# A change to a kernel

A Trainium2 kernel in raw Bass. Each change is traced through the code before it is run; then its result is given, and at the end why.

## The inputs

The reference program's inputs, by name, type and shape:

~~~text
L0_attn_x: float32 [8, 1024, 256]
L0_attn_Wq: float32 [256, 256]
L0_attn_Wk: float32 [256, 256]
L0_attn_Wv: float32 [256, 256]
L0_attn_Wo: float32 [256, 256]
L0_attn_Wa: float32 [256, 16]
L0_attn_ba: float32 [16]
L0_attn_Wb: float32 [256, 16]
L0_attn_bb: float32 [16]
L0_attn_Wgd: float32 [256, 128]
L0_attn_Wgu: float32 [128, 256]
L0_attn_rms_w: float32 [16, 16]
L0_attn_qcw: float32 [256, 4]
L0_attn_qcb: float32 [256]
L0_attn_kcw: float32 [256, 4]
L0_attn_kcb: float32 [256]
L0_attn_vcw: float32 [256, 4]
L0_attn_vcb: float32 [256]
L0_ffn_gate_w: float32 [256, 8]
L0_ffn_w1: float32 [8, 256, 512]
L0_ffn_b1: float32 [8, 512]
L0_ffn_ln1_g: float32 [8, 512]
L0_ffn_ln1_b: float32 [8, 512]
L0_ffn_w2: float32 [8, 512, 256]
L0_ffn_b2: float32 [8, 256]
L0_ffn_ln_g: float32 [256]
L0_ffn_ln_b: float32 [256]
~~~

## The kernel

This version passes the check below. Parts that the changes do not touch are left out, as marked.

~~~python
from contextlib import ExitStack
import concourse.bass as bass
from concourse import mybir
F32 = mybir.dt.float32
F16 = mybir.dt.float16
I32 = mybir.dt.int32
ALU = mybir.AluOpType
ACT = mybir.ActivationFunctionType
AX = mybir.AxisListType.X
P = 128
B, T, D = 8, 1024, 256
H, DH = 16, 16
E, HID = 8, 512
TB = 128
NB = T // TB
KC = D // P
MC = HID // P
TAPS = 4
HALO = TAPS - 1
GRP = 3 * KC
HB = B // 2
HT = HB * TB
NG = NB * B
NTOK = NG * P
ROWS = 512
TILES = 2 * NTOK // ROWS + E - 1
SLOTS = TILES * ROWS
XW = D + 1
BIG = 32768.0
RING = 4
UNITS = 2 * GRP + 2 + 2 + 4
STORED = UNITS - 2
GT = 8
NGT = TB // GT
STEP = 9
LN_EPS = 1e-5
RMS_EPS = 1e-6
NORM_MIN = 1e-12
HEAD_STEPS = 3 * 2 + 2 + 3 * 3 + 6
OUT_STEPS = 3
GROUP_STEPS = GT * STEP + OUT_STEPS
BLOCK_STEPS = 4 + 3 * 3
MAGIC = float(0x5F3759DF)
def bass_delta_moe(nc, x, wqkv, cw, wab, wgd, wgu, wo, gate, w1, w2, b2, rows, cols, out):
    ctx = ExitStack()
    with ctx:
        def sb(name, shape, dt=F32):
            return ctx.enter_context(nc.sbuf_tensor(name, shape, dt))
        def ps(name, shape, dt=F32):
            return ctx.enter_context(nc.psum_tensor(name, shape, dt))
        def sem(name):
            return ctx.enter_context(nc.semaphore(name))
        def dram(name, shape, dt=F32):
            return nc.dram_tensor(name, shape, dt, kind="Internal").ap()
# ... lines 55 to 60 left out
        xs_dram = dram("xs_scratch", (SLOTS, XW))
        ys_dram = dram("ys_scratch", (SLOTS, D))
        z_dram = dram("z_scratch", (NG, P, D))
        ecol_dram = dram("ecol_scratch", (E, P, 2 * MC))
# ... lines 65 to 75 left out
        CONSTS = (1.5, -1.0)
# ... lines 77 to 80 left out
        WPW = KC * TAPS * 3 * D
# ... lines 82 to 94 left out
        NCOL = cols.shape[1]
# ... lines 96 to 99 left out
        ECOL = 3 * MC
# ... lines 101 to 104 left out
        w_mean = sb("w_mean", [P, E * KC])
        x_in = sb("x_in", [P, RING, D])
        xn_row = sb("xn_row", [P, RING, D])
        xhl = sb("xhl", [P, RING, 2 * D], F16)
        junk = sb("junk", [P, 2, HID])
        stat = sb("stat", [P, RING, 6])
        rowpair = sb("rowpair", [P, RING, 2, XW])
        xT_flat = sb("xT", [P, 2 * 2 * KC * B * (HALO + TB)], F16)
        xT = xT_flat[:, :].rearrange("p (a h k b t) -> p a h k b t", a=2, h=2, k=KC, b=B)
# ... lines 114 to 133 left out
        posf = sb("posf", [P, 2, NG])
        posi = sb("posi", [P, 2, NG], I32)
        wsel = sb("wsel", [P, 2, NG])
        kq = sb("kq", [P, 2, 2, DH, TB])
# ... lines 138 to 151 left out
        cmp_flat = head_tmp[:, :, :].rearrange("p a b -> p (a b)").bitcast(F16)
        HG = NG // 2
        cmp_gt = cmp_flat[:, 0:HG * E * E].rearrange("p (b e f) -> p b e f", b=HG, e=E)
        cmp_eq = cmp_flat[:, HG * E * E:2 * HG * E * E].rearrange("p (b e f) -> p b e f", b=HG, e=E)
        ks = sb("ks", [P, DH])
        qs = sb("qs", [P, GT, DH])
        upd = sb("upd", [P, GT, DH])
        o_t1 = sb("o_t1", [P, GT, DH])
        o_t2 = sb("o_t2", [P, GT, DH])
        o_ms = sb("o_ms", [P, TB])
        o_r = sb("o_r", [P, TB])
        o_n = sb("o_n", [P, TB])
        W1W = 2 * 2 * KC * HID
        w1_sb = wp_flat[:, 0:W1W].rearrange("p (s h k c) -> p s h k c", s=2, h=2, k=KC)
        w2_sb = wp_flat[:, W1W:W1W + 2 * 2 * MC * D].bitcast(F32).rearrange("p (s m d) -> p s m d", s=2, m=MC)
        XTW = 2 * 2 * KC * ROWS
        xt_e = xT_flat[:, 0:XTW].rearrange("p (s k h r) -> p s k h r", s=2, k=KC, h=2)
        x_e = xT_flat[:, XTW:XTW + 2 * 2 * MC * XW].bitcast(F32).rearrange("p (s c w) -> p s c w", s=2, c=MC)
        x_e16 = xT_flat[:, XTW:XTW + 2 * 2 * MC * XW].rearrange("p (s c w) -> p s c w", s=2, c=MC)
        ecol_sb = sb("ecol_sb", [P, 2, 2, MC])
        brow1 = sb("brow1", [2, 2, HID], F16)
        brow2 = sb("brow2", [2, 2, D], F16)
        w_slot = sb("w_slot", [P, 2, MC])
        ssq = sb("ssq", [P, 8])
        svar = sb("svar", [P, 8])
        srstd = sb("srstd", [P, 8])
        t_sb = sb("t_sb", [P, 2, HID])
        act_sb = sb("act_sb", [P, 2, MC, 2 * P])
        y_sb = sb("y_sb", [P, 2, 2, D])
        fstat = sb("fstat", [P, RING, 6])
        s_sb = sb("s_sb", [P, 2, D])
        oT_v = wp_flat[:, 0:2 * KC * B * TB].bitcast(F32).rearrange("p (g b t) -> p g b t", g=KC, b=B)
        x_ps = ps("x_ps", [P, 2, 2, HT], F16)
        h_ps = ps("h_ps", [P, 2, HT])
        t_ps = ps("t_ps", [P, MC, 2 * P])
        y_ps = ps("y_ps", [P, 2, D])
        l_ps = ps("l_ps", [P, HT])
        def unit_ps(i):
            return h_ps[:, i, :] if i < 2 else t_ps[:, 2 * (i - 2):2 * (i - 1), :].rearrange("p a b -> p (a b)")
        xtr_ps = x_ps[:, :, 0, :].rearrange("p r (h k t) -> p r h k t", h=2, k=KC)
        so_ps = (y_ps[:, 0, :], l_ps[:, 0:D])
        names = """w_in w1_raw0 w1_raw1 w1_free w1_split w1_out const_ready wsplit setup_done
        b1_ps b1_ready b1_out b1_in brow_split brow_out zero_out dsetup
        x_in0 x_in1 x_in2 x_in3 xn_out0 xn_out1 xn_out2 xn_out3 xh_out0 xh_out1 xh_out2 xh_out3
        xsum xneg xctr xsq xstat xpow xn_ready xhi_ready xlo_ready halo_done tr_full tr_free lg_full lg_free
        u_full u_free gd_ready stage_out0 stage_out1 stage_out2 stage_out3
        heads_in head_step step block_step o_ready o_out
        gmax gexp dgate sel_ready pre_full ddisp pos_ready et_ready
        pair_in0 pair_in1 pair_in2 pair_in3 pair_w scat0 scat1 scat2 scat3
        xe_in0 xe_in1 w1_e0 w1_e1 w2_e0 w2_e1 x_tr x_ev wt_done h_full sq_done var_done r_done t_done t_tr g_done y_full y_ev y_out0 y_out1
        fx_in0 fx_in1 fx_in2 fx_in3 ga0 ga1 ga2 ga3 f_add f_acc fsum fneg fctr fsum2 fvar frstd z_norm fmul z_ready z_silu
        z_out0 z_out1 z_out2 z_out3
        og_in oT_in og_done s_full s_free ax_in0 ax_in1 ax_in2 ax_in3 a_mul res_done out0 out1 out2 out3""".split()
        s = {n: sem(n) for n in names}
        def ring(name, n=RING):
            return [s[f"{name}{i}"] for i in range(n)]
        x_in_s, xn_out_s, xh_out_s, stage_out_s = ring("x_in"), ring("xn_out"), ring("xh_out"), ring("stage_out")
        pair_in_s, scat_s, fx_in_s, ga_s = ring("pair_in"), ring("scat"), ring("fx_in"), ring("ga")
        z_out_s, ax_in_s, out_s = ring("z_out"), ring("ax_in"), ring("out")
        w1_raw_s, xe_in_s, w1_e_s, w2_e_s, y_out_s = ring("w1_raw", 2), ring("xe_in", 2), ring("w1_e", 2), ring("w2_e", 2), ring("y_out", 2)
        N_CONST = 13 + len(CONSTS)
        N_IN = 9
        N_STORE = NB * STORED
        def stage_index(tau, w):
            return tau * STORED + (w if w < 2 * GRP else w - 2)
        kq_flat = kq[:, :, :, :, :].rearrange("p a b d t -> p (a b d t)")
        taps_b = kq_flat[:, 0:TAPS * 3 * D].rearrange("p (k c) -> p k c", k=TAPS)
        wqkv_raw = kq_flat[:, TAPS * 3 * D:(TAPS + KC) * 3 * D].rearrange("p (k c) -> p k c", k=KC)
        pair_flat = rowpair[:, :, :, :].rearrange("p r a w -> p (r a w)")
        wtap = pair_flat[:, 0:3 * D]
        wgd_raw = pair_flat[:, 3 * D:3 * D + KC * P].rearrange("p (k c) -> p k c", k=KC)
        wab_raw = pair_flat[:, 3 * D + KC * P:3 * D + KC * P + KC * 2 * H].rearrange("p (k c) -> p k c", k=KC)
        brow32 = pair_flat[0:E, 1100:1100 + HID + D]
        y_flat = y_sb[:, :, :, :].rearrange("p a c d -> p (a c d)")
        brow16 = t_sb[:, :, :].rearrange("p a b -> p (a b)").bitcast(F16)[0:E, 0:2 * (HID + D)].rearrange("p (h c) -> p h c", h=2)
        w1_raw = y_flat.rearrange("p (s h) -> p s h", s=2)
        w1_ctr = s_sb[:, :, :].rearrange("p s d -> p (s d)")
        w1_parts = head_tmp[:, :, :].rearrange("p a b -> p (a b)").bitcast(F16)[:, 0:2 * KC * HID].rearrange(
            "p (h k c) -> p h k c", h=2, k=KC)
        zeros = act_sb[:, :, :, :].rearrange("p a m t -> p (a m t)")[:, 0:MC * XW].rearrange("p (c w) -> p c w", c=MC)
        block = ctx.enter_context(nc.Block())
        def tile_of(dram_, n):
            tau, b = n // B, n % B
            return dram_[b, tau * TB:(tau + 1) * TB, :]
        @block.sync
        def _(sp):
            sp.dma_start(cols_sb[:, :], cols).then_inc(s["w_in"], 16)
            sp.dma_start(rows_sb[:, :, :], rows.rearrange("(o r) d -> o r d", o=1).broadcast_to([P, 2, D])).then_inc(s["w_in"], 16)
            sp.dma_start(taps_b, cw.rearrange("(o k) c -> o k c", o=1).broadcast_to([P, TAPS, 3 * D])).then_inc(s["w_in"], 16)
            sp.dma_start(wqkv_raw, wqkv.rearrange("(k p) c -> p k c", p=P)).then_inc(s["w_in"], 16)
            sp.dma_start(wgd_raw, wgd.rearrange("(k p) c -> p k c", p=P)).then_inc(s["w_in"], 16)
            sp.dma_start(wab_raw, wab.rearrange("(k p) c -> p k c", p=P)).then_inc(s["w_in"], 16)
            sp.dma_start(wgu_sb[:, :], wgu).then_inc(s["w_in"], 16)
            sp.dma_start(wo_sb[:, :, :], wo.rearrange("(k p) c -> p k c", p=P)).then_inc(s["w_in"], 16)
            sp.dma_start(gate_sb[:, :, :], gate.rearrange("(k p) c -> p k c", p=P)).then_inc(s["w_in"], 16)
            for n in range(RING):
                sp.dma_start(x_in[:, n, :], tile_of(x, n)).then_inc(x_in_s[n], 16)
            sp.wait_ge(s["b1_ready"], 1)
            sp.dma_start(b1_dram.rearrange("e (m p) -> p (e m)", p=P), b1_ctr[:, :, :].rearrange("p e m -> p (e m)"),
                         allow_slow_non_contiguous=True).then_inc(s["b1_out"], 16)
            sp.dma_start(ecol_dram.rearrange("e p c -> p e c"),
# ... lines 253 to 264 left out
            def row_step(n):
                sl = n % RING
                sp.wait_ge(s["xn_ready"], n + 1)
                if n + RING < NG:
                    sp.dma_start(x_in[:, sl, :], tile_of(x, n + RING)).then_inc(x_in_s[sl], 16)
                sp.dma_start(xn_dram[n], xn_row[:, sl, :]).then_inc(xn_out_s[sl], 16)
                sp.wait_ge(s["xlo_ready"], n + 1)
                sp.dma_start(xh_dram[n], xhl[:, sl, :].bitcast(F32)).then_inc(xh_out_s[sl], 16)
            def unit_store(tau, w):
# ... lines 274 to 283 left out
                elif w < 2 * GRP + 4:
                    half = w - 2 * GRP - 2
                    for which in range(2):
                        dst = ab_dram[tau, which, half * HB:(half + 1) * HB, :, :]
                        sp.dma_start(dst.rearrange("b h t -> h b t"),
                                     src[which * H:(which + 1) * H, :].rearrange("p (b t) -> p b t", b=HB)).then_inc(done, 8 * 2)
                else:
                    half, g = (w - 2 * GRP - 4) // 2, w % 2
                    sp.dma_start(gate_dram[tau, g, :, half * HT:(half + 1) * HT], src).then_inc(done, 16)
            def stage_total(slot, upto):
                n = 0
                for i in range(slot, upto, RING):
                    w = i % STORED
                    n += 32 if 2 * GRP <= w < 2 * GRP + 2 else 16
                return n
            def load_heads(tau):
                par = tau % 2
                for sl in range(RING):
                    sp.wait_ge(stage_out_s[sl], stage_total(sl, (tau + 1) * STORED))
                if tau >= 2:
                    sp.wait_ge(s["o_out"], (tau - 1) * 16)
                for src, dst in ((1, kq[:, par, 0, :, :]), (0, kq[:, par, 1, :, :]), (2, bv[:, par, :, :])):
                    sp.dma_start(dst.rearrange("p d t -> p (d t)"),
                                 qkv_dram[tau, src].rearrange("b (h d) t -> (b h) (d t)", h=H)).then_inc(s["heads_in"], 16)
                for which, dst in ((0, decay[:, par, :]), (1, beta[:, par, :])):
                    sp.dma_start(dst, ab_dram[tau, which].rearrange("b h t -> (b h) t")).then_inc(s["heads_in"], 16)
            def store_o(tau):
                sp.wait_ge(s["o_ready"], tau + 1)
                sp.dma_start(o_dram[tau].rearrange("b (h j) t -> (b h) (j t)", h=H),
                             kq[:, tau % 2, 1, :, :].rearrange("p j t -> p (j t)")).then_inc(s["o_out"], 16)
# ... lines 314 to 317 left out
            for tau in range(NB):
                for w in range(UNITS):
                    unit_store(tau, w)
                    if tau + 1 < NB and 2 <= w < 2 + B:
                        row_step((tau + 1) * B + w - 2)
                    if tau == 0 and w == 4:
                        sp.wait_ge(s["brow_split"], 2)
                        sp.dma_start(brow_dram, brow16).then_inc(s["brow_out"], 16)
# ... lines 326 to 337 left out
            def pair_load(g):
                sl = g % RING
                if g >= RING:
                    sp.wait_ge(scat_s[sl], g // RING * 32)
                for a in range(2):
                    sp.dma_start(rowpair[:, sl, a, 0:D], xh_dram[g]).then_inc(pair_in_s[sl], 16)
            for g in range(RING):
                pair_load(g)
# ... lines 346 to 355 left out
            def load_rows(k):
                sl = k % 2
                if k >= 2:
                    sp.wait_ge(s["x_tr"], 2 * (k - 1))
                    sp.wait_ge(s["wt_done"], k - 1)
                sp.dma_start(x_e[:, sl, :, :], xs_dram.rearrange("(k c p) w -> k p c w", c=MC, p=P)[k]).then_inc(xe_in_s[sl], 16)
            def load_w1(k):
# ... lines 363 to 366 left out
                sp.dma_start(w1_sb[:, sl, :, :, :].rearrange("p h k c -> p (h k c)"),
                             w1_dram[bass.ds(e, 1)].rearrange("o p c -> (o p) c")).then_inc(w1_e_s[sl], 16)
                sp.dma_start(brow1[:, sl, :], brow_dram[bass.ds(e, 1), :, 0:HID].rearrange("o h c -> (o h) c")).then_inc(w1_e_s[sl], 16)
                if k >= 2:
                    sp.wait_ge(s["y_full"], 4 * (k - 1))
                sp.dma_start(ecol_sb[:, sl, :, :].rearrange("p n m -> p (n m)"),
                             ecol_dram[bass.ds(e, 1)].rearrange("o p c -> (o p) c")).then_inc(w2_e_s[sl], 16)
                sp.dma_start(w2_sb[:, sl, :, :],
                             w2[bass.ds(e, 1)].rearrange("o (m p) d -> p (o m) d", p=P)).then_inc(w2_e_s[sl], 16)
                sp.dma_start(brow2[:, sl, :], brow_dram[bass.ds(e, 1), :, HID:HID + D].rearrange("o h c -> (o h) c")).then_inc(w2_e_s[sl], 16)
            ys_view = ys_dram.rearrange("(u c p) d -> u p c d", c=2, p=P)
            def store_y(u):
                sp.wait_ge(s["y_ev"], 2 * u + 2)
                sp.dma_start(ys_view[u], y_sb[:, u % 2, :, :]).then_inc(y_out_s[u % 2], 16)
# ... lines 381 to 395 left out
            def xn_load(g):
                sl = g % RING
                if g >= RING:
                    sp.wait_ge(s["z_silu"], g - RING + 1)
                sp.dma_start(x_in[:, sl, :], xn_dram[g]).then_inc(fx_in_s[sl], 16)
            for g in range(RING):
                xn_load(g)
            for g in range(NG):
                sp.wait_ge(s["z_silu"], g + 1)
                sp.dma_start(z_dram[g], xhl[:, g % RING, :].bitcast(F32)).then_inc(z_out_s[g % RING], 16)
                if g + RING < NG:
# ... lines 407 to 409 left out
            def res_load(g):
                sl = g % RING
                if g >= RING:
                    sp.wait_ge(s["res_done"], g - RING + 1)
                sp.dma_start(x_in[:, sl, :], tile_of(x, g)).then_inc(ax_in_s[sl], 16)
                sp.dma_start(xn_row[:, sl, :], z_dram[g]).then_inc(ax_in_s[sl], 16)
            for g in range(RING):
                res_load(g)
            for tau in range(NB):
# ... lines 419 to 430 left out
                for b in range(B):
                    n = tau * B + b
                    sp.wait_ge(s["res_done"], n + 1)
                    sp.dma_start(tile_of(out, n), rowpair[:, n % RING, 0, 0:D]).then_inc(out_s[n % RING], 16)
                    if n + RING < NG:
                        res_load(n + RING)
# ... lines 437 to 439 left out
        def _(pe):
            def split3(out_, w_hi, w_lo, x_hi, x_lo, n, of):
                parts = ((w_hi, x_hi), (w_hi, x_lo), (w_lo, x_hi))
                for i, (a_, b_) in enumerate(parts):
                    last = nc.tensor.matmul(out_, a_, b_, start=(n == 0 and i == 0), stop=(n == of - 1 and i == 2))
                return last
            pe.wait_ge(s["const_ready"], N_CONST)
# ... lines 447 to 451 left out
            def transposes(n):
                sl = n % RING
                pe.wait_ge(s["xlo_ready"], n + 1)
                if n >= 2:
                    pe.wait_ge(s["tr_free"], n - 1)
                for h in range(2):
                    for k in range(KC):
                        last = nc.tensor.transpose(xtr_ps[:, n % 2, h, k, :], xhl[:, sl, h * D + k * P:h * D + (k + 1) * P], ident16[:, :])
                last.then_inc(s["tr_full"], 1)
            def xpart(tau, h, k, half):
                return xT[:, tau % 2, h, k, half * HB:(half + 1) * HB, HALO:]
            def unit(tau, w):
# ... lines 464 to 480 left out
                elif w < 2 * GRP + 4:
                    half = w - 2 * GRP - 2
                    for k in range(KC):
                        last = split3(o_[0:2 * H, :].rearrange("p (b t) -> p b t", b=HB), wab_hi[:, k, :], wab_lo[:, k, :],
                                      xpart(tau, 0, k, half), xpart(tau, 1, k, half), k, KC)
                else:
                    half, g = (w - 2 * GRP - 4) // 2, w % 2
                    pe.wait_ge(s["gd_ready"], tau * 2 + half + 1)
# ... lines 489 to 492 left out
            for tau in range(NB):
# ... lines 494 to 496 left out
                for b in range(B):
                    for k in range(KC):
                        xh, xl = xT[:, tau % 2, 0, k, b, HALO:], xT[:, tau % 2, 1, k, b, HALO:]
                        for i, (a_, b_) in enumerate(((xh, gate_hi), (xh, gate_lo), (xl, gate_hi), (xl, gate_lo))):
                            last = nc.tensor.matmul(l_ps[:, b * E:(b + 1) * E], a_, b_[:, k, :],
                                                    start=k == 0 and i == 0, stop=k == KC - 1 and i == 3)
                last.then_inc(s["lg_full"], 1)
                for w in range(UNITS):
                    unit(tau, w)
                    if tau + 1 < NB and 2 <= w < 2 + B:
                        transposes((tau + 1) * B + w - 2)
            pe.wait_ge(s["sel_ready"], 1)
# ... lines 509 to 513 left out
            def rows_in(k):
                sl = k % 2
                pe.wait_ge(xe_in_s[sl], 16 * (k // 2 + 1))
                for j in range(KC):
                    if k >= 1:
                        pe.wait_ge(s["x_ev"], 2 * (k - 1) + j + 1)
                    else:
                        pe.wait_ge(s["tr_free"], NG)
                    for h in range(2):
# ... lines 523 to 526 left out
            def hidden(u):
# ... lines 528 to 532 left out
                for c in range(2):
# ... lines 534 to 536 left out
                    for j in range(KC):
                        for i, (h, wh) in enumerate(((0, 0), (0, 1), (1, 0))):
                            nc.tensor.matmul(h_ps[:, c, :], xt_e[:, sl, j, h, r], w1_sb[:, sl, wh, j, :],
                                             start=j == 0 and i == 0, stop=False)
                    nc.tensor.matmul(h_ps[:, c, :], ones16[:, :], brow1[:, sl, :], start=False, stop=True).then_inc(s["h_full"], 1)
            def turn(u):
                if u >= 1:
                    pe.wait_ge(s["g_done"], MC * u)
                for c in range(2):
                    pe.wait_ge(s["t_done"], 2 * u + c + 1)
                    for m in range(MC):
                        last = nc.tensor.transpose(t_ps[:, m, c * P:(c + 1) * P], t_sb[:, c, m * P:(m + 1) * P], ident[:, :])
                        if c == 1:
                            last.then_inc(s["t_tr"], 1)
                        elif m == MC - 1:
                            last.then_inc(s["t_tr"], 1)
# ... lines 553 to 568 left out
            for u in range(2 * TILES):
# ... lines 570 to 572 left out
                expert_out(u)
                if u % 2 == 0 and u // 2 + 1 < TILES:
                    rows_in(u // 2 + 1)
            pe.wait_ge(s["y_ev"], 4 * TILES)
# ... lines 577 to 586 left out
        def _(act):
            A = nc.scalar.activation
            act.wait_ge(s["setup_done"], 1)
            act.wait_ge(s["b1_ready"], 1)
            def stats(n):
                sl = n % RING
                act.wait_ge(x_in_s[sl], (n // RING + 1) * 16)
                if n >= RING:
                    act.wait_ge(s["xn_ready"], n - RING + 1)
                A(junk[:, 0, 0:D], x_in[:, sl, :], ACT.Identity, accum_out=stat[:, sl, 0:1]).then_inc(s["xsum"], 1)
                act.wait_ge(s["xsum"], n + 1)
                A(stat[:, sl, 1:2], stat[:, sl, 0:1], ACT.Copy, scale=-1.0 / D).then_inc(s["xneg"], 1)
                act.wait_ge(s["xneg"], n + 1)
                A(x_in[:, sl, :], x_in[:, sl, :], ACT.Identity, bias=stat[:, sl, 1:2]).then_inc(s["xctr"], 1)
                act.wait_ge(s["xctr"], n + 1)
                A(junk[:, 0, 0:D], x_in[:, sl, :], ACT.Square, accum_out=stat[:, sl, 2:3]).then_inc(s["xsq"], 1)
                act.wait_ge(s["xsq"], n + 1)
                A(stat[:, sl, 3:4], stat[:, sl, 2:3], ACT.Copy, scale=1.0 / D, bias=LN_EPS).then_inc(s["xstat"], 1)
            def norm(n):
                sl = n % RING
                act.wait_ge(s["xpow"], n + 1)
                if n >= RING:
                    act.wait_ge(xn_out_s[sl], n // RING * 16)
                    act.wait_ge(xh_out_s[sl], n // RING * 16)
                    act.wait_ge(s["tr_full"], n - RING + 1)
                A(xn_row[:, sl, :], x_in[:, sl, :], ACT.Copy, scale=stat[:, sl, 4:5]).then_inc(s["xn_ready"], 1)
                act.wait_ge(s["xn_ready"], n + 1)
                A(xhl[:, sl, 0:D], xn_row[:, sl, :], ACT.Copy).then_inc(s["xhi_ready"], 1)
            def columns(n):
                tau, b = n // B, n % B
                act.wait_ge(s["tr_full"], n + 1)
                if tau >= 2 and b == 0:
                    act.wait_ge(s["u_full"], (tau - 1) * UNITS - 4)
                    act.wait_ge(s["halo_done"], tau)
                A(xT[:, tau % 2, :, :, b, HALO:].rearrange("p h k t -> p (h k) t"),
                  xtr_ps[:, n % 2, :, :, :].rearrange("p h k t -> p (h k) t"), ACT.Copy).then_inc(s["tr_free"], 1)
            def unit(tau, w):
# ... lines 624 to 640 left out
                elif w < 2 * GRP + 4:
                    A(stage[0:2 * H, st % RING, :], o_[0:2 * H, :], ACT.Sigmoid, bias=ab_b).then_inc(s["u_free"], 1)
                else:
                    A(stage[:, st % RING, :], o_, ACT.Sigmoid).then_inc(s["u_free"], 1)
            def stage_total(slot, upto):
                n = 0
                for i in range(slot, upto, RING):
                    w = i % STORED
                    n += 32 if 2 * GRP <= w < 2 * GRP + 2 else 16
                return n
            for n in range(B + 3):
# ... lines 652 to 674 left out
            def rows_ev(k):
                sl = k % 2
                act.wait_ge(xe_in_s[sl], 16 * (k // 2 + 1))
                if k >= 2:
                    act.wait_ge(s["y_ev"], 4 * (k - 1))
                A(w_slot[:, sl, :], x_e[:, sl, :, D:D + 1].rearrange("p c w -> p (c w)"), ACT.Copy).then_inc(s["wt_done"], 1)
                for j in range(KC):
                    act.wait_ge(s["x_tr"], 2 * k + j + 1)
                    if k >= 2:
                        act.wait_ge(s["h_full"], 4 * (k - 1))
                    A(xt_e[:, sl, j, :, :].rearrange("p h r -> p (h r)"), x_ps[:, j, :, :].rearrange("p h r -> p (h r)"),
                      ACT.Copy).then_inc(s["x_ev"], 1)
            def squares(u):
                for c in range(2):
                    q = 2 * u + c
                    act.wait_ge(s["h_full"], q + 1)
                    if q >= 8:
                        act.wait_ge(s["r_done"], q - 7)
                    A(junk[:, c, :], h_ps[:, c, :], ACT.Square, accum_out=ssq[:, q % 8:q % 8 + 1]).then_inc(s["sq_done"], 1)
                for c in range(2):
                    q = 2 * u + c
                    act.wait_ge(s["r_done"], q + 1)
                    if u >= 1:
                        act.wait_ge(s["t_tr"], 5 * u)
                    A(t_sb[:, c, :], h_ps[:, c, :], ACT.Copy, scale=srstd[:, q % 8:q % 8 + 1]).then_inc(s["t_done"], 1)
            def gelu(u):
                k = u // 2
                sl = k % 2
                if u % 2 == 0:
                    act.wait_ge(w2_e_s[sl], 48 * (k // 2 + 1))
                if u >= 2:
                    act.wait_ge(s["y_full"], 2 * (u - 1))
                for m in range(MC):
                    act.wait_ge(s["t_tr"], 5 * u + (m // 2) * 2 + 3)
                    A(act_sb[:, u % 2, m, :], t_ps[:, m, :], ACT.Gelu, bias=ecol_sb[:, sl, 1, m:m + 1],
                      scale=ecol_sb[:, sl, 0, m:m + 1]).then_inc(s["g_done"], 1)
            def out_ev(u):
                k, hf = u // 2, u % 2
                if u >= 2:
                    act.wait_ge(y_out_s[u % 2], 16 * (u // 2))
                for c in range(2):
                    act.wait_ge(s["y_full"], 2 * u + 2)
                    A(y_sb[:, u % 2, c, :], y_ps[:, c, :], ACT.Copy, scale=w_slot[:, k % 2, 2 * hf + c:2 * hf + c + 1]).then_inc(s["y_ev"], 1)
            act.wait_ge(s["zero_out"], TILES * 16)
            act.wait_ge(s["brow_out"], 16)
            act.wait_ge(s["w1_out"], 16 * (E + 1))
            act.wait_ge(s["pos_ready"], 1)
            rows_ev(0)
            squares(0)
            for u in range(2 * TILES):
                gelu(u)
                if u + 1 < 2 * TILES:
                    squares(u + 1)
                out_ev(u)
                if u % 2 == 0 and u // 2 + 1 < TILES:
                    rows_ev(u // 2 + 1)
            def fstats(g):
                sl = g % RING
                st = fstat[:, sl, :]
                act.wait_ge(s["f_acc"], g + 1)
                A(junk[:, 0, 0:D], x_in[:, sl, :], ACT.Identity, accum_out=st[:, 0:1]).then_inc(s["fsum"], 1)
                act.wait_ge(s["fsum"], g + 1)
                A(st[:, 1:2], st[:, 0:1], ACT.Copy, scale=-1.0 / D).then_inc(s["fneg"], 1)
                act.wait_ge(s["fneg"], g + 1)
                A(x_in[:, sl, :], x_in[:, sl, :], ACT.Identity, bias=st[:, 1:2]).then_inc(s["fctr"], 1)
                act.wait_ge(s["fctr"], g + 1)
                A(junk[:, 0, 0:D], x_in[:, sl, :], ACT.Square, accum_out=st[:, 2:3]).then_inc(s["fsum2"], 1)
                act.wait_ge(s["fsum2"], g + 1)
                A(st[:, 3:4], st[:, 2:3], ACT.Copy, scale=1.0 / D, bias=LN_EPS).then_inc(s["fvar"], 1)
            def fscale(g):
                sl = g % RING
                act.wait_ge(s["frstd"], g + 1)
                A(x_in[:, sl, :], x_in[:, sl, :], ACT.Copy, scale=fstat[:, sl, 4:5]).then_inc(s["z_norm"], 1)
            def fsilu(g):
                sl = g % RING
                act.wait_ge(s["z_ready"], g + 1)
                if g >= RING:
                    act.wait_ge(z_out_s[sl], g // RING * 16)
                A(xhl[:, sl, :].bitcast(F32), x_in[:, sl, :], ACT.Silu).then_inc(s["z_silu"], 1)
            for i in range(NG + 2):
                if i < NG:
                    fstats(i)
                if 1 <= i < NG + 1:
                    fscale(i - 1)
                if i >= 2:
                    fsilu(i - 2)
            for n in range(NG):
                act.wait_ge(s["s_full"], n + 1)
                if n >= 2:
                    act.wait_ge(s["a_mul"], n - 1)
                A(s_sb[:, n % 2, :], so_ps[n % 2], ACT.Copy).then_inc(s["s_free"], 1)
        @block.gpsimd
        def _(pool):
            G = nc.gpsimd
            G.memset(ident[:, :], 0.0).then_inc(s["const_ready"], 1)
            G.memset(tri[:, :], 1.0).then_inc(s["const_ready"], 1)
            G.memset(below[:, :, :], 1.0).then_inc(s["const_ready"], 1)
            G.memset(seg[:, :, :], 1.0).then_inc(s["const_ready"], 1)
            pool.wait_ge(s["const_ready"], 4)
            G.affine_select(out=ident[:, :], in_=ident[:, :], compare_op=ALU.not_equal, fill=1.0, base=0,
                            pattern=[[-1, P]], channel_multiplier=1).then_inc(s["const_ready"], 1)
            G.affine_select(out=tri[:, :], in_=tri[:, :], compare_op=ALU.is_gt, fill=0.0, base=0,
                            pattern=[[1, P]], channel_multiplier=-1).then_inc(s["const_ready"], 1)
            G.affine_select(out=below[:, :, :], in_=below[:, :, :], compare_op=ALU.is_gt, fill=0.0, base=0,
                            pattern=[[1, E], [-1, E]], channel_multiplier=0).then_inc(s["const_ready"], 1)
            G.memset(seg[:, :, 0:1], 0.0).then_inc(s["const_ready"], 1)
            G.memset(over_hid[:, :], 1.0 / HID).then_inc(s["const_ready"], 1)
            G.memset(ones[:, :], 1.0).then_inc(s["const_ready"], 1)
            G.memset(ones16[:, :], 1.0).then_inc(s["const_ready"], 1)
            G.memset(minus_half[:, :], -0.5).then_inc(s["const_ready"], 1)
# ... lines 785 to 790 left out
            def split(hi, lo, full):
                nonlocal n
                G.tensor_copy(hi, full).then_inc(s["wsplit"], 1)
                pool.wait_ge(s["wsplit"], n + 1)
                G.tensor_tensor(lo, full, hi, ALU.subtract).then_inc(s["wsplit"], 1)
                n += 2
# ... lines 797 to 806 left out
            for g in range(KC):
                G.tensor_scalar(wo_sb[:, g, :], wo_sb[:, g, :], rms_col[:, g:g + 1], None, ALU.mult).then_inc(s["wsplit"], 1)
                n += 1
            G.memset(xT[:, 1, :, :, :, TB:], 0.0).then_inc(s["wsplit"], 1)
# ... lines 811 to 820 left out
            def halo(tau):
                par = tau % 2
                if tau > 0:
                    pool.wait_ge(s["tr_free"], tau * B)
                if tau >= 2:
                    pool.wait_ge(s["u_full"], (tau - 1) * UNITS - 4)
                G.tensor_copy(xT[:, par, :, :, :, 0:HALO].rearrange("p h k b t -> p (h k b) t"),
                              xT[:, 1 - par, :, :, :, TB:].rearrange("p h k b t -> p (h k b) t")).then_inc(s["halo_done"], 1)
            def rstd_of(n):
                sl = n % RING
                pool.wait_ge(s["xstat"], n + 1)
                G.tensor_tensor(stat[:, sl, 4:5], stat[:, sl, 3:4], minus_half[:, 0:1], ALU.pow).then_inc(s["xpow"], 1)
            def low(n):
                sl = n % RING
                pool.wait_ge(s["xhi_ready"], n + 1)
                G.tensor_tensor(xhl[:, sl, D:2 * D], xn_row[:, sl, :], xhl[:, sl, 0:D], ALU.subtract).then_inc(s["xlo_ready"], 1)
            for tau in range(NB):
                if tau == 0:
                    halo(0)
                for b in range(B + 1):
                    if b < B:
                        rstd_of(tau * B + b)
                    if b >= 1:
                        low(tau * B + b - 1)
                if tau + 1 < NB:
                    halo(tau + 1)
                if tau == 0:
                    pool.wait_ge(s["b1_in"], 32)
                    G.tensor_copy(brow16[:, 0, :], brow32).then_inc(s["brow_split"], 1)
                    pool.wait_ge(s["brow_split"], 1)
                    G.tensor_tensor(brow16[:, 1, :], brow32, brow16[:, 0, :], ALU.subtract).then_inc(s["brow_split"], 1)
            pool.wait_ge(s["pos_ready"], 1)
            pool.wait_ge(s["zero_out"], TILES * 16)
            for g in range(NG):
                sl = g % RING
                if g >= RING:
                    pool.wait_ge(scat_s[sl], g // RING * 32)
                pool.wait_ge(pair_in_s[sl], 32 * (g // RING + 1))
                for a in range(2):
                    G.tensor_copy(rowpair[:, sl, a, D:D + 1], wsel[:, a, g:g + 1]).then_inc(s["pair_w"], 1)
                pool.wait_ge(s["pair_w"], 2 * g + 2)
                for a in range(2):
                    G.indirect_dma_start(xs_dram, bass.IndirectOffsetOnAxis(posi[:, a, g:g + 1], 0), rowpair[:, sl, a, :],
                                         None).then_inc(scat_s[sl], 16)
            for q in range(4 * TILES):
                c = slice(q % 8, q % 8 + 1)
                pool.wait_ge(s["sq_done"], q + 1)
                if q >= 8:
                    pool.wait_ge(s["t_done"], q - 7)
                G.tensor_scalar(svar[:, c], ssq[:, c], 1.0 / HID, LN_EPS, ALU.mult, ALU.add).then_inc(s["var_done"], 1)
                pool.wait_ge(s["var_done"], q + 1)
                G.tensor_tensor(srstd[:, c], svar[:, c], minus_half[:, 0:1], ALU.pow).then_inc(s["r_done"], 1)
            for q in range(2):
                pool.wait_ge(y_out_s[q], TILES * 16)
            def gather(g):
                sl = g % RING
                if g >= RING:
                    pool.wait_ge(s["f_acc"], g - RING + 1)
                for a in range(2):
                    G.indirect_dma_start(rowpair[:, sl, a, 0:D], None, ys_dram,
                                         bass.IndirectOffsetOnAxis(posi[:, a, g:g + 1], 0)).then_inc(ga_s[sl], 16)
            def add_up(g):
                sl = g % RING
                pool.wait_ge(ga_s[sl], 32 * (g // RING + 1))
                pool.wait_ge(fx_in_s[sl], 16 * (g // RING + 1))
                G.tensor_tensor(x_in[:, sl, :], x_in[:, sl, :], rowpair[:, sl, 0, 0:D], ALU.add).then_inc(s["f_add"], 1)
                pool.wait_ge(s["f_add"], g + 1)
                G.tensor_tensor(x_in[:, sl, :], x_in[:, sl, :], rowpair[:, sl, 1, 0:D], ALU.add).then_inc(s["f_acc"], 1)
            def frstd(g):
                sl = g % RING
                pool.wait_ge(s["fvar"], g + 1)
                G.tensor_tensor(fstat[:, sl, 4:5], fstat[:, sl, 3:4], minus_half[:, 0:1], ALU.pow).then_inc(s["frstd"], 1)
            def affine(g):
                sl = g % RING
                pool.wait_ge(s["z_norm"], g + 1)
                G.tensor_tensor(x_in[:, sl, :], x_in[:, sl, :], rows_sb[:, 0, :], ALU.mult).then_inc(s["fmul"], 1)
                pool.wait_ge(s["fmul"], g + 1)
                G.tensor_tensor(x_in[:, sl, :], x_in[:, sl, :], rows_sb[:, 1, :], ALU.add).then_inc(s["z_ready"], 1)
            for g in range(3):
                gather(g)
            add_up(0)
            for i in range(NG + 1):
                if i + 3 < NG:
                    gather(i + 3)
                if i + 1 < NG:
                    add_up(i + 1)
                if i < NG:
                    frstd(i)
                if i >= 1:
                    affine(i - 1)
            for n in range(NG):
                tau, b = n // B, n % B
                sl = n % RING
                if b == 0:
                    pool.wait_ge(s["og_in"], 16 * (tau + 1))
                    pool.wait_ge(s["oT_in"], 32 * (tau + 1))
                    for half in range(2):
                        r = slice(half * HT, (half + 1) * HT)
                        G.tensor_tensor(og[:, :, r], og[:, :, r],
                                        oT_v[:, :, half * HB:(half + 1) * HB, :].rearrange("p g b t -> p g (b t)"), ALU.mult).then_inc(s["og_done"], 1)
                pool.wait_ge(ax_in_s[sl], 32 * (n // RING + 1))
                pool.wait_ge(s["s_free"], n + 1)
                G.tensor_tensor(xn_row[:, sl, :], xn_row[:, sl, :], s_sb[:, n % 2, :], ALU.mult).then_inc(s["a_mul"], 1)
                pool.wait_ge(s["a_mul"], n + 1)
                if n >= RING:
                    pool.wait_ge(out_s[sl], n // RING * 16)
                G.tensor_tensor(rowpair[:, sl, 0, 0:D], xn_row[:, sl, :], x_in[:, sl, :], ALU.add).then_inc(s["res_done"], 1)
        @block.vector
        def _(dve):
            V = nc.vector
            d = [0]
            def setup(ins):
                ins.then_inc(s["dsetup"], 1)
                d[0] += 1
                dve.wait_ge(s["dsetup"], d[0])
            dve.wait_ge(s["w_in"], N_IN * 16)
            dve.wait_ge(s["b1_ps"], 1)
            setup(V.tensor_reduce(b1_mean[:, :], l_ps[:, 0:E * MC].rearrange("p (e m) -> p e m", m=MC), AX, ALU.add))
            V.tensor_tensor(b1_ctr[:, :, :], b1_col,
                            b1_mean[:, :].rearrange("p (e o) -> p e o", o=1).broadcast_to([P, E, MC]),
                            ALU.subtract).then_inc(s["b1_ready"], 1)
            for e in range(E):
                for k in range(KC):
                    c = e * KC + k
                    dve.wait_ge(w1_raw_s[k], (e + 1) * 16)
                    setup(V.tensor_reduce(w_mean[:, c:c + 1], w1_raw[:, k, :], AX, ALU.add))
                    setup(V.tensor_scalar(w_mean[:, c:c + 1], w_mean[:, c:c + 1], 1.0 / HID, None, ALU.mult))
                    V.tensor_scalar(w1_ctr, w1_raw[:, k, :], w_mean[:, c:c + 1], None, ALU.subtract).then_inc(s["w1_free"], 1)
                    dve.wait_ge(s["w1_free"], c + 1)
                    if e:
                        dve.wait_ge(s["w1_out"], (e + 1) * 16)
                    setup(V.tensor_copy(w1_parts[:, 0, k, :], w1_ctr))
                    if k == KC - 1:
                        V.tensor_tensor(w1_parts[:, 1, k, :], w1_ctr, w1_parts[:, 0, k, :], ALU.subtract).then_inc(s["w1_split"], 1)
                        dve.wait_ge(s["w1_split"], e + 1)
                    else:
                        setup(V.tensor_tensor(w1_parts[:, 1, k, :], w1_ctr, w1_parts[:, 0, k, :], ALU.subtract))
            setup(V.memset(state[:, 0, :, :], 0.0))
            dve.wait_ge(s["setup_done"], 1)
            dve.wait_ge(s["const_ready"], N_CONST)
            dve.wait_ge(s["w1_out"], (E + 1) * 16)
            def heads(tau, par):
# ... lines 963 to 965 left out
                def go(ins):
                    ins.then_inc(s["head_step"], 1)
                    n[0] += 1
                    dve.wait_ge(s["head_step"], hs + n[0])
                def dot(out_, a_, b_):
                    go(V.tensor_tensor(head_tmp[:, :, :], a_, b_, ALU.mult))
                    go(V.tensor_reduce(out_, head_tmp[:, :, :].rearrange("p d t -> p t d"), AX, ALU.add))
# ... lines 973 to 975 left out
                dot(c_qk[:, par, :], k_, q_)
                go(V.tensor_scalar(head_norm[:, :, :], head_norm[:, :, :], NORM_MIN, None, ALU.max))
                go(V.tensor_scalar(r_kq[:, :, :].bitcast(I32), head_norm[:, :, :].bitcast(I32), -0.5, MAGIC, ALU.mult, ALU.add))
                for _ in range(3):
# ... lines 980 to 992 left out
            def go(ins):
                ins.then_inc(s["dgate"], 1)
                gn[0] += 1
                dve.wait_ge(s["dgate"], gn[0])
            def last_of(ap, n):
                shape = list(ap.shape) + [n]
                return ap.rearrange("p a (b o) -> p a b o", o=1).broadcast_to(shape) if len(ap.shape) == 3 else \
                    ap.rearrange("p (a o) -> p a o", o=1).broadcast_to(shape)
            def gating(hf):
# ... lines 1002 to 1013 left out
                go(V.tensor_reduce(sl_, cmp_gt, AX, ALU.add))
                go(V.tensor_scalar(sl_, sl_, 1.5, None, ALU.is_lt))
                dve.wait_ge(s["gexp"], hf + 1)
                go(V.tensor_tensor(ex, sl_, ex, ALU.mult))
# ... lines 1018 to 1020 left out
            def flat(ap):
                return ap.rearrange("p a b -> p (a b)")
            def dispatch():
# ... lines 1024 to 1029 left out
                NT = NTOK // ROWS
# ... lines 1031 to 1039 left out
                go(V.tensor_reduce(etile_f[:, :], c3, AX, ALU.add))
                go(V.tensor_scalar(etile_f[:, :], etile_f[:, :], float(E - 1), None, ALU.min))
                V.tensor_copy(etile[:, :], etile_f[:, :]).then_inc(s["et_ready"], 1)
                go(V.tensor_scalar(bt_e[:, :], bt_e[:, :], float(ROWS), None, ALU.mult))
                go(V.tensor_tensor(cum[:, :, :], cum[:, :, :], last_of(bt_e[:, :], NG), ALU.add))
                pos = shifted
                go(V.tensor_tensor(pos[:, :, :], l_ps[:, :].rearrange("p (g e) -> p g e", e=E), cum[:, :, :].rearrange("p e g -> p g e"), ALU.add))
                hit = expd
                for a in range(2):
                    off, op, back = ((-BIG, ALU.min, BIG), (1.0, ALU.max, -1.0))[a]
                    go(V.scalar_tensor_tensor(out=flat(hit[:, :, :]), in0=flat(pos[:, :, :]), scalar=off, in1=flat(sel[:, :, :]), op0=ALU.add, op1=ALU.mult))
                    go(V.tensor_reduce(posf[:, a, :], hit[:, :, :], AX, op))
                    go(V.tensor_scalar(posf[:, a, :], posf[:, a, :], back, None, ALU.add))
                    go(V.tensor_tensor(hit[:, :, :], pos[:, :, :], last_of(posf[:, a, :], E), ALU.is_equal))
                    go(V.tensor_tensor(hit[:, :, :], hit[:, :, :], comb[:, :, :], ALU.mult))
                    go(V.tensor_reduce(wsel[:, a, :], hit[:, :, :], AX, ALU.add))
                V.tensor_copy(posi[:, :, :], posf[:, :, :]).then_inc(s["pos_ready"], 1)
            def recurrence(tau, par):
                heads(tau, par)
                k_all, q_all = kq[:, par, 0, :, :], kq[:, par, 1, :, :]
                with dve.Fori(0, NGT) as grp:
                    base = (grp + tau * NGT) * GROUP_STEPS
                    n = [0]
                    def do(ins):
                        ins.then_inc(s["step"], 1)
                        n[0] += 1
                        return n[0]
                    def done(k_):
                        dve.wait_ge(s["step"], 1 + OUT_STEPS + base + k_)
                    for i in range(GT):
                        t = bass.ds(grp * GT + i, 1)
                        S_in, S_out = state[:, i % 2, :, :], state[:, (i + 1) % 2, :, :]
                        k_t = k_all[:, :, t].rearrange("p i o -> p o i").broadcast_to([P, DH, DH])
                        q_t = q_all[:, :, t].rearrange("p i o -> p o i")
                        hw = DH // 2
                        done(n[0] if i else -OUT_STEPS)
                        a1 = do(V.tensor_tensor(prod_k[:, :, :], S_in, k_t, ALU.mult))
                        do(V.tensor_tensor(prod_q[:, 0:hw, :], S_in[:, 0:hw, :], q_t.broadcast_to([P, hw, DH]), ALU.mult))
# ... lines 1078 to 1091 left out
                        do(V.scalar_tensor_tensor(out=S_out, in0=S_in, scalar=decay[:, par, t], in1=outer[:, :, :],
                                                  op0=ALU.mult, op1=ALU.add))
                    ts_ = bass.ds(grp * GT, GT)
                    def per_token(ap):
                        return ap[:, par, ts_].rearrange("p (t o) -> p t o", o=1).broadcast_to([P, GT, DH])
# ... lines 1097 to 1105 left out
                def go_(ins):
                    ins.then_inc(s["block_step"], 1)
                    n[0] += 1
                    dve.wait_ge(s["block_step"], bs + n[0])
# ... lines 1110 to 1131 left out
def kernel(**inputs):
# ... lines 1133 to 1135 left out
    a = {k[3:]: np.asarray(v) for k, v in inputs.items()}
    f = {k[5:] if k.startswith("attn_") else k[4:] + "_f": v for k, v in a.items()}
    def by_partition(v, chunks):
        return v.reshape(chunks, P).T
# ... lines 1140 to 1156 left out
    for name, v in arrays.items():
        v = np.ascontiguousarray(v)
        maps[f"in_{name}"] = v
        args.append(nc.dram_tensor(f"in_{name}", v.shape, mybir.dt.from_np(v.dtype), kind="ExternalInput").ap())
    out = nc.dram_tensor("out_0", f["x"].shape, F32, kind="ExternalOutput").ap()
# ... lines 1162 to 1165 left out
~~~

## The check

Each version is built for the chip and then run in the instruction-level simulator with its race detector on. The run must end, and the outputs must be finite and agree with the reference within bounds. A version can fail by a data race, a semaphore race, a deadlock, NaN or inf, wrong values, a read of memory that it has not written, or a refusal by the build. The simulator fills memory that was never written with NaN and refuses most reads of bytes that still belong to an earlier tile.

## Change 1, to the kernel above

~~~diff
--- before.py
+++ after.py
@@ -199,7 +199,7 @@
         gmax gexp dgate sel_ready pre_full ddisp pos_ready et_ready
         pair_in0 pair_in1 pair_in2 pair_in3 pair_w scat0 scat1 scat2 scat3
         xe_in0 xe_in1 w1_e0 w1_e1 w2_e0 w2_e1 x_tr x_ev wt_done h_full sq_done var_done r_done t_done t_tr g_done y_full y_ev y_out0 y_out1
-        fx_in0 fx_in1 fx_in2 fx_in3 ga0 ga1 ga2 ga3 f_add f_acc fsum fneg fctr fsum2 fvar frstd z_norm fmul z_ready z_silu
+        fx_in0 fx_in1 fx_in2 fx_in3 ga0 ga1 ga2 ga3 fsum fneg fctr fsum2 fvar frstd z_norm fmul z_ready z_silu
         z_out0 z_out1 z_out2 z_out3
         og_in oT_in og_done s_full s_free ax_in0 ax_in1 ax_in2 ax_in3 a_mul res_done out0 out1 out2 out3""".split()
         s = {n: sem(n) for n in names}
@@ -731,7 +731,7 @@
             def fstats(g):
                 sl = g % RING
                 st = fstat[:, sl, :]
-                act.wait_ge(s["f_acc"], g + 1)
+                act.wait_ge(ga_s[sl], 32 * (g // RING + 1))
                 A(junk[:, 0, 0:D], x_in[:, sl, :], ACT.Identity, accum_out=st[:, 0:1]).then_inc(s["fsum"], 1)
                 act.wait_ge(s["fsum"], g + 1)
                 A(st[:, 1:2], st[:, 0:1], ACT.Copy, scale=-1.0 / D).then_inc(s["fneg"], 1)
@@ -872,20 +872,14 @@
                 G.tensor_tensor(srstd[:, c], svar[:, c], minus_half[:, 0:1], ALU.pow).then_inc(s["r_done"], 1)
             for q in range(2):
                 pool.wait_ge(y_out_s[q], TILES * 16)
-            def gather(g):
+            def gather(g, a):
                 sl = g % RING
-                if g >= RING:
-                    pool.wait_ge(s["f_acc"], g - RING + 1)
-                for a in range(2):
-                    G.indirect_dma_start(rowpair[:, sl, a, 0:D], None, ys_dram,
-                                         bass.IndirectOffsetOnAxis(posi[:, a, g:g + 1], 0)).then_inc(ga_s[sl], 16)
-            def add_up(g):
-                sl = g % RING
-                pool.wait_ge(ga_s[sl], 32 * (g // RING + 1))
-                pool.wait_ge(fx_in_s[sl], 16 * (g // RING + 1))
-                G.tensor_tensor(x_in[:, sl, :], x_in[:, sl, :], rowpair[:, sl, 0, 0:D], ALU.add).then_inc(s["f_add"], 1)
-                pool.wait_ge(s["f_add"], g + 1)
-                G.tensor_tensor(x_in[:, sl, :], x_in[:, sl, :], rowpair[:, sl, 1, 0:D], ALU.add).then_inc(s["f_acc"], 1)
+                if a == 0:
+                    pool.wait_ge(fx_in_s[sl], 16 * (g // RING + 1))
+                else:
+                    pool.wait_ge(ga_s[sl], 32 * (g // RING) + 16)
+                G.indirect_dma_start(x_in[:, sl, :], None, ys_dram, bass.IndirectOffsetOnAxis(posi[:, a, g:g + 1], 0),
+                                     compute_op=ALU.add).then_inc(ga_s[sl], 16)
             def frstd(g):
                 sl = g % RING
                 pool.wait_ge(s["fvar"], g + 1)
@@ -897,17 +891,18 @@
                 pool.wait_ge(s["fmul"], g + 1)
                 G.tensor_tensor(x_in[:, sl, :], x_in[:, sl, :], rows_sb[:, 1, :], ALU.add).then_inc(s["z_ready"], 1)
             for g in range(3):
-                gather(g)
-            add_up(0)
+                gather(g, 0)
+            for g in range(2):
+                gather(g, 1)
             for i in range(NG + 1):
-                if i + 3 < NG:
-                    gather(i + 3)
-                if i + 1 < NG:
-                    add_up(i + 1)
                 if i < NG:
                     frstd(i)
                 if i >= 1:
                     affine(i - 1)
+                if 1 <= i and i + 2 < NG:
+                    gather(i + 2, 0)
+                if 1 <= i and i + 1 < NG:
+                    gather(i + 1, 1)
             for n in range(NG):
                 tau, b = n // B, n % B
                 sl = n % RING
~~~

### Trace

1. The diff, hunk by hunk.
 - Names: `f_add` and `f_acc` leave the semaphore list.
 - `fstats(g)` on the Scalar engine: the wait `f_acc >= g+1` becomes `ga_s[sl] >= 32*(g//RING+1)`.
 - `gather(g)` and `add_up(g)` become `gather(g, a)`. The destination moves from `rowpair[:, sl, a, 0:D]` to `x_in[:, sl, :]` with `compute_op=ALU.add`. Waits are on `fx_in_s[sl]` (a=0) or `ga_s[sl]` (a=1).
 - Pool loop: prologue `gather(0..2, 0)` and `gather(0..1, 1)`; in the loop `gather(i+2, 0)` and `gather(i+1, 1)` follow `frstd(i)` and `affine(i-1)`.

2. Names. Printed uses of `f_acc` were `fstats`, `gather` and `add_up`; `f_add` was in `add_up` only. All are rewritten. Lines 381-395 and 407-409 are left out, and no printed line still names either semaphore. `fx_in_s` and `ga_s` are still built by `ring`.

3. Legality of the new operand. The DMA is issued on `G`, an indirect gather into SBUF with add, fp32 to fp32. The Trainium skill's DMA page allows accumulation during DMA only for descriptors generated by GpSimd, which holds here. No cast occurs: `ys_dram` and `x_in` are F32. `x_in[:, sl, :]` is [128, 256], the same shape as the old destination and the same row width as `ys_dram`. The call keeps the operand order of the old gather. Each destination element is named once, and repeated source rows would be harmless.

4. Coverage. NG = 64. For a=0 the prologue covers 0, 1, 2. The loop covers i+2 for i = 1..61, so 3..63. For a=1 the prologue covers 0, 1, and the loop covers i+1 for i = 1..62, so 2..63. Each (g, a) is issued exactly once, and a=0 of a g always precedes its a=1: `gather(3,0)` is in i=1 and `gather(3,1)` in i=2; `gather(2,0)` is in the prologue and `gather(2,1)` in i=1.

5. Is the base value present before the first add? `xn_load(g)` writes `x_in[:, sl, :]` from `xn_dram[g]` and adds 16 to `fx_in_s[sl]`. `gather(g,0)` waits for 16, 32, ... at g = 0, 4, .... At g=63, sl=3, the wait is 16*16 = 256, which is the sixteenth load on that slot. The accumulate therefore reads landed data.

6. Can the two adds into one slot overlap? The DMA page warns that an accumulate reads its destination and writes later, so another access landing between is lost. `gather(g,1)` first waits `ga_s[sl] >= 32*(g//RING) + 16`. For g=0 that is 16, the full increment of a=0. For g=4 it is 48, for g=63 it is 496. With only a=0 of that g in flight above the base of 32*(g//RING), reaching the value means all 16 increments of a=0.

7. Is the base really settled before `gather(4,0)`? Could increments of `gather(0,1)` still be arriving and mix with those of `gather(4,0)`? `gather(4,0)` waits `fx_in0 >= 32`. That load is issued after SP waits `z_silu >= 1` in `xn_load(4)`. `fsilu(0)` comes after `fstats(0)` on the Scalar queue, and `fstats(0)` waited `ga_s[0] >= 32`. So both gathers of g=0 had landed. The same chain holds for every g >= 4. No wait can be met by a mix of increments.

8. `fstats(g)` reads and then rewrites `x_in[:, sl, :]`. Its wait of 32*(g//RING+1) needs both DMAs of g, and the second was issued only after the first landed, the first only after the load. The order load, y0, y1, statistics is complete. The next accumulate into that slot lies behind `z_silu` and a new load, so later readers `fscale`, `affine` and `fsilu` are safe as well.

9. Deadlock, first trips. Prologue: `gather(0,1)` waits `ga0` 16 and `gather(1,1)` waits `ga1` 16, both produced by DMAs already issued. Pool i=0: `frstd(0)` needs `fvar` 1, from `fstats(0)`, which needs `ga0` 32: issued. Pool i=1: `frstd(1)` needs `fstats(1)`, ga1 = 32: issued. `affine(0)` needs `z_norm` 1, from `fscale(0)` in the Scalar engine's trip 1, after `fstats(1)`: available. Then `gather(3,0)` waits `fx_in3 >= 16`, an initial load, and `gather(2,1)` waits `ga2 >= 16`.

10. Pool i=2: `frstd(2)` needs `fstats(2)`, ga2 = 32, issued in pool i=1. `affine(1)` needs `z_norm` 2, in Scalar trip 2 after `fstats(2)`. `gather(4,0)` needs load 4, hence `z_silu` 1: `fsilu(0)` at the end of Scalar trip 2, needing `z_ready` 1 from `affine(0)` in pool i=1. No further gather is needed by trip 2. Did placing `gather(3,1)` behind `gather(4,0)` close a cycle? `fsilu(0)` precedes `fstats(3)` on the Scalar queue, so it does not.

11. Middle trip i=20: `gather(22,0)` needs the sixth load on slot 2, issued after `z_silu >= 19`, produced by `fsilu(18)` in Scalar trip 20. That trip needs `fstats(20)` (gather(20,1), pool i=19), `frstd(19)` (pool i=19), `z_ready` 19 (`affine(18)`, pool i=19) and `z_out2 >= 64`, an SP store of g=14 behind `z_silu` 15. All lie earlier. SP reaches load 22 after storing g=18; line details at 407-409 are left out, but the printed condition `if g + RING < NG` and `xn_load`'s wait give this position.

12. Tail. Pool i=61 issues `gather(63,0)` and `gather(62,1)`; i=62 issues `gather(63,1)`; i=63 runs `frstd(63)`; i=64 runs `affine(63)`, needing `fscale(63)` in Scalar trip 64. `fsilu(63)` is in trip 65. The counts close.

13. Waits lost with `add_up`. The old `f_acc` also protected reuse of `rowpair` by gathers; no gather writes it now. The final phase writes `rowpair[:, sl, 0, 0:D]`. Could that overtake a scatter still reading it? The last scatters, g=60..63, have no printed Pool wait on `scat_s`. Pool does wait for both `y_out_s` totals before any gather, and those outputs depend on the loads of `xs_dram`. The SP wait between scatters and those loads falls in lines 346-355, left out and unchanged. The old gathers wrote the same `rowpair` bytes at that same point, after the same `y_out_s` waits; the later final write comes after those waits too.

14. End of phase: `res_load(0..3)` overwrites `x_in` without a wait inside. SP has passed `z_silu >= 64`, which follows `fstats(63)` and all `ga` totals of 512. No accumulate is in flight.

15. `ys_dram` reads still follow both `y_out_s` waits. `fstat` reuse: `fscale(g-4)` precedes `fstats(g)` in Scalar order, after waiting `frstd`, and Pool's next `frstd(g)` write waits `fvar`. The Scalar engine has itself waited `z_norm`'s producing input `frstd`, and Pool waited `z_norm` in `affine`, so no protection came from `f_acc` alone.

16. Values. The old sum was (xn + y0) + y1 in fp32. The new one adds y0 then y1 onto xn in fp32, in the same order.

17. Weighing. No fault was found. The riskiest new access is the second accumulate into `x_in[:, sl, :]`, closed by `pool.wait_ge(ga_s[sl], 32 * (g // RING) + 16)`; slot reuse is closed by `fx_in_s` behind `z_silu`. What remains is whether the builder accepts the gather with an add, which the Trainium skill supports for GpSimd in general. The forecast is a pass.

Verdict before the run: it passes the check (chance of passing: 88 in 100).

### Result

The version passed the check. It also gave the right result on a Trainium2 chip.

## Why change 1 passed

A near version deadlocked:

~~~text
DeadlockException: Deadlock detected!
simulate(): machine quiescent with 62 timeline(s) still parked — deadlock:
  core 0 I-11147: parked on SemWait { wait: SyncWait { sync_type: semaphore, id: 217, ant_name: Some("og_done"), wait_mode: sem_ge_imm, wait_value: Some(1), wait_reg: None }, receive_overhead_ns: 29 }
  core 0 I-15593: parked on SemWait { wait: SyncWait { sync_type: semaphore, id: 206, ant_name: Some("frstd"), wait_mode: sem_ge_imm, wait_value: Some(2), wait_reg: None }, receive_overhead_ns: 8 }
[cut]
~~~

From that version to this one:

~~~diff
--- before.py
+++ after.py
@@ -896,12 +896,12 @@
                 gather(g, 1)
             for i in range(NG + 1):
-                if i + 3 < NG:
-                    gather(i + 3, 0)
-                if i + 2 < NG:
-                    gather(i + 2, 1)
                 if i < NG:
                     frstd(i)
                 if i >= 1:
                     affine(i - 1)
+                if 1 <= i and i + 2 < NG:
+                    gather(i + 2, 0)
+                if 1 <= i and i + 1 < NG:
+                    gather(i + 1, 1)
             for n in range(NG):
                 tau, b = n // B, n % B
~~~

The sums hold because each read-modify-write on `x_in` has a full completion count before it. `gather(g, 0)` waits for `fx_in_s`, `gather(g, 1)` waits for `32 * (g // RING) + 16`, and `fstats` waits for `32 * (g // RING + 1)`. The Trainium skill's DMA page says an accumulate overlapping another write to the same bytes loses data, and that the full count means landed.

The closest risk was Pool order. `gather(4, 0)` needs `fx_in0 >= 32`. That load waits for `z_silu >= 1`, so it needs `fsilu(0)`, which waits for `z_ready` from `affine(0)`. The near version issued `gather(i + 3, 0)` first in trip i=1, so Pool stopped there with `affine(0)` and `frstd(1)` behind it. The message fits: `frstd` awaited at 2 is likely the Scalar engine in `fscale(1)`, after `fstats(2)`. `og_done` at 1 is a later-phase wait, starved downstream. The message does not name Pool's own wait in the part shown.

Here `frstd(i)` and `affine(i - 1)` come first, and `gather(4, 0)` moves to i=2, after `affine(0)` and `affine(1)`. The deciding rule is the code's own wait chain on an in-order Pool program.

The trace in hindsight. The forecast was right. Step 10 decided it: it followed `gather(4,0)` through load 4 and `fsilu(0)` to `affine(0)` "in pool i=1", and step 11 repeated the chain with numbers that recount correctly (`z_silu >= 19`, `z_out2 >= 64`). Steps 5 to 8 closed the accumulate order. Steps 2, 11 and 13 leaned on left-out lines, and step 13 partly on what the old gathers did. The result settles the doubt of step 17: the build accepts the indirect gather with `compute_op=ALU.add`, and the chip gave the right result.

To carry over. When a DMA accumulates straight into a ring buffer, its issue must also wait until that slot's next load has landed. Trace whether that load depends on work that the same queue issues later, and check that each accumulate waits for the full count of the one before.
